# A change to a kernel

A Trainium2 kernel in raw Bass. Each change is traced through the code before it is run; then its result is given, and at the end why.

## The inputs

From the reference program:

~~~python
kernel_name = 'mk_xattn_ffn_d1_seqx_r8_5c8827'
~~~

The reference program's inputs, by name, type and shape:

~~~text
x: float32 [1, 1024, 128]
ctx_1024: float32 [1, 6404, 128]
L0_xattn_w_cq: float32 [128]
L0_xattn_b_cq: float32 []
L0_xattn_w_c: float32 [128]
L0_xattn_b_c: float32 []
L0_xattn_w_q: float32 [128]
L0_xattn_b_q: float32 []
L0_xattn_W_l: float32 [128, 512]
L0_xattn_b_l: float32 [128]
L0_ffn_wr: float32 [128, 8]
L0_ffn_br: float32 [8]
L0_ffn_w1: float32 [8, 128, 512]
L0_ffn_b1: float32 [8, 512]
L0_ffn_w2: float32 [8, 512, 128]
L0_ffn_b2: float32 [8, 128]
~~~

## The kernel

This version passes the check below. Parts that the changes do not touch are left out, as marked.

~~~python
import concourse.bass as bass
from concourse import mybir
from contextlib import ExitStack
import math
F32 = mybir.dt.float32
F16 = mybir.dt.float16
I32 = mybir.dt.int32
ACT = mybir.ActivationFunctionType
ALU = mybir.AluOpType
AX = mybir.AxisListType
P = 128
def build(nc, x, ctxT, ctx, w_cq, w_c, w_q, b3, wlT, b_l, wr, br, w1, b1, w2, b2, out):
    N, D = x.shape
    Q = ctx.shape[0]
    E, _, F = w1.shape
    T = N // P
    QT = -(-Q // P)
    QF = Q // P
    QTAIL = Q - QF * P
    QP = QT * P
    FC = F // P
    CH = 512
    NCH = -(-Q // CH)
    GR = 2 * CH
    NG = -(-Q // GR)
    TW = GR // P
    TAILP = QP - (NG - 1) * GR
    GS = 16.0
    LIFT = 14 * math.log(2.0)
    EPS = 1e-5
    WC = E * F // (T // 2)
    NB = T + E - 1
    ROUTE_CONSTS = 17
    ROW = 2 * D + 1
    NOWHERE = 1 << 20
    RING = 3
    XRE = E * F + (F + D) + (F + D) // 2
    LAG = 4
    def cols(k, size):
        return k * size, min((k + 1) * size, Q)
    def tiles(e):
        return range(e * TW, min((e + 1) * TW, QT))
    es = ExitStack()
    with es:
        def sb(name, shape, dt=F32):
            return es.enter_context(nc.sbuf_tensor(name, shape, dt))
        def sem(name):
            return es.enter_context(nc.semaphore(name))
        c_sb = sb("c_sb", [P, T, D])
        cT = sb("cT", [P, N])
        gh = sb("gh", [P, N], F16)
        gl = sb("gl", [P, N], F16)
        stageT = sb("stageT", [P, Q])
        w1p = sb("w1p", [P, 2, E * F], F16)
        w2p = sb("w2p", [P, 2, E * F], F16)
        qTh = sb("qTh", [P, Q], F16)
        qTl = sb("qTl", [P, Q], F16)
        qn = sb("qn", [P, QT, 2, D], F16)
        S = sb("S", [P, Q])
        Pf = sb("Pf", [P, 3, GR])
        Phl = sb("Phl", [P, 3, 2, GR], F16)
        Ptail = sb("Ptail", [P, 2, TAILP], F16)
        PT = sb("PT", [P, 2 * QT, P], F16)
        a_sb = sb("a_sb", [P, N])
        g32 = a_sb
        idf = sb("idf", [P, P])
        ones = sb("ones", [P, P])
        mv = sb("mv", [P, T, 2])
        st = sb("st", [P, T, 6])
        rstd = sb("rstd", [P, T])
        sc1 = sb("sc1", [P, T])
        sc2 = sb("sc2", [P, T])
        mxp = sb("mxp", [P, NG])
        mx = sb("mx", [P, T])
        negb = sb("negb", [P, T])
        Lp = sb("Lp", [P, T * NG])
        Ls = sb("Ls", [P, 1])
        Li = sb("Li", [P, 1])
        otmp = sb("otmp", [P, D])
        vecs = sb("vecs", [P, 4])
        vecs16 = sb("vecs16", [P, 2])
        b3s = sb("b3s", [3, 1])
        b3r = sb("b3r", [3, T])
        wl = sb("wl", [P, 4, D])
        blr = sb("blr", [P, D])
        row_term = sb("row_term", [P, T])
        Mrow = sb("Mrow", [P, T])
        m1 = sb("m1", [P, 1])
        m2 = sb("m2", [1, 1])
        nM = sb("nM", [P, 1])
        eb = sb("eb", [P, T])
        es1 = sb("es1", [P, 1])
        warm = sb("warm", [P, 2])
        Bi = sb("Bi", [P, 1])
        q2c = sb("q2c", [P, 1])
        wc2 = sb("wc2", [P, D])
        wrs = sb("wrs", [P, E])
        brs = sb("brs", [P, E])
        stageN = PT[:, :, :].rearrange("p j c -> p (j c)").bitcast(F32)
        x_re = stageT[:, XRE:XRE + N].rearrange("p (t d) -> p t d", d=D)
        b12 = stageT[:, XRE + N:XRE + N + (F + D) // 2].bitcast(F16)
        pick = stageT[:, E * F:E * F + E * P // 2].bitcast(F16).rearrange("p (e w) -> p e w", w=P)
        empty = stageT[:, E * F + E * P // 2:E * F + E * P // 2 + ROW]
        before = sb("before", [P, P], F16)
        ones16 = sb("ones16", [P, P], F16)
        iota_e = sb("iota_e", [P, E])
        ints = sb("ints", [P, NB * E], I32)
        kedge = sb("kedge", [P, E, T])
        slot_no = sb("slot_no", [P, NB, E])
        tri = sb("tri", [P, E, E])
        token = sb("token", [P, T], I32)
        ids = sb("ids", [P, RING], I32)
        aT, caT = qTh[:, 0:2 * N].bitcast(F32), qTh[:, 2 * N:4 * N].bitcast(F32)
        pay = qTl[:, 0:2 * T * ROW].bitcast(F32).rearrange("p (t w) -> p t w", w=ROW)
        at = [0]
        def carve(n, dt=F32):
            at[0] += n
            return S[:, at[0] - n:at[0]].bitcast(dt) if dt != F32 else S[:, at[0] - n:at[0]]
        xblk = carve(RING * D).rearrange("p (r d) -> p r d", d=D)
        rest = carve(NB * (D + 1)).rearrange("p (b w) -> p b w", w=D + 1)
        hf = carve(RING * F).rearrange("p (r f) -> p r f", f=F)
        more = carve(E * T).rearrange("p (a b) -> p a b", b=T)
        rank = carve(T * E).rearrange("p (a b) -> p a b", b=E)
        rsc = carve(T * E).rearrange("p (a b) -> p a b", b=E)
        cand = carve(T * E).rearrange("p (a b) -> p a b", b=E)
        past = carve(NB * E).rearrange("p (a b) -> p a b", b=E)
        oneh = carve(T * E // 2, F16).rearrange("p (a b) -> p a b", b=E)
        nblk, sblk, eblk = carve(E), carve(E), carve(E)
        posf, rmx, bexpf = carve(T), carve(T), carve(NB)
        pos, bexp = carve(T, I32), carve(NB, I32)
        Pc = Phl[:, :, :, :].rearrange("p r a w -> p (r a w)")
        hp = Pc[:, 0:RING * 2 * F].rearrange("p (r a f) -> p r a f", r=RING, a=2)
        xTp = Pc[:, RING * 2 * F:RING * 2 * F + RING * 2 * P].rearrange("p (r a w) -> p r a w", r=RING, a=2)
        x2n = pay[:, :, 0:D]
        x1 = pay[:, :, D:2 * D]
        x2T = Pf[:, 0, 0:N]
        yf = stageT[:, 0:RING * D].rearrange("p (r d) -> p r d", d=D)
        yt = stageT[:, RING * D:2 * RING * D].rearrange("p (r d) -> p r d", d=D)
        x_sb = Pf[:, 0, :].rearrange("p (t d) -> p t d", d=D)
        b12f = stageT[0:40, E * F:E * F + F + D]
        b12t = stageT[0:40, E * F + F + D:E * F + F + D + (F + D) // 2].bitcast(F16)
        psS = [es.enter_context(nc.psum_tensor(f"psS{i}", [P, GR], F32)) for i in range(3)]
        psX = es.enter_context(nc.psum_tensor("psX", [P, CH], F32))
        psO = es.enter_context(nc.psum_tensor("psO", [P, CH], F32))
        psA = [psO, psX]
        x_landed = sem("x_landed")
        x_re_landed = sem("x_re_landed")
        x_re_ready = sem("x_re_ready")
        small_landed = sem("small_landed")
        qT_landed = [sem(f"qT_landed{n}") for n in range(NG)]
        qn_landed = [sem(f"qn_landed{n}") for n in range(NG)]
        qtail_landed = sem("qtail_landed")
        late_landed = sem("late_landed")
        w_landed = [sem(f"w_landed{k}") for k in range(T)]
        out_landed = sem("out_landed")
        consts_ready = sem("consts_ready")
        tail_zeroed = sem("tail_zeroed")
        var_ready = sem("var_ready")
        sqrt_ready = sem("sqrt_ready")
        c_ready = sem("c_ready")
        cT_in_psum = sem("cT_in_psum")
        g_ready = sem("g_ready")
        vecs16_ready = sem("vecs16_ready")
        cT_ready = sem("cT_ready")
        late_g_ready = sem("late_g_ready")
        late_gh_ready = sem("late_gh_ready")
        late_gl_ready = sem("late_gl_ready")
        qTh_ready = sem("qTh_ready")
        qTl_ready = sem("qTl_ready")
        qTl_pool_ready = sem("qTl_pool_ready")
        qnh_ready = sem("qnh_ready")
        qn_ready = sem("qn_ready")
        scores_in_psum = sem("scores_in_psum")
        scores_out = sem("scores_out")
        max_parts = sem("max_parts")
        negb_ready = sem("negb_ready")
        exp_done = sem("exp_done")
        pT_landed = [sem(f"pT_landed{e}") for e in range(NG)]
        high_done = sem("high_done")
        low_done = sem("low_done")
        low_pool_done = sem("low_pool_done")
        pv_done = sem("pv_done")
        o_small = sem("o_small")
        o_out = sem("o_out")
        row_term_in_psum = sem("row_term_in_psum")
        row_term_ready = sem("row_term_ready")
        m1_ready = sem("m1_ready")
        m1T_in_psum = sem("m1T_in_psum")
        m2_ready = sem("m2_ready")
        top_in_psum = sem("top_in_psum")
        nM_ready = sem("nM_ready")
        eb_ready = sem("eb_ready")
        q2c_in_psum = sem("q2c_in_psum")
        wc2_ready = sem("wc2_ready")
        aT_in_psum = sem("aT_in_psum")
        caT_ready = sem("caT_ready")
        z_in_psum = sem("z_in_psum")
        x2n_ready = sem("x2n_ready")
        x2T_in_psum = sem("x2T_in_psum")
        x2T_ready = sem("x2T_ready")
        router_in_psum = sem("router_in_psum")
        chosen_ready = sem("chosen_ready")
        ranks_in_psum = sem("ranks_in_psum")
        dve_chain = sem("dve_chain")
        route_consts = sem("route_consts")
        w_high = sem("w_high")
        w_low = sem("w_low")
        b12_landed = sem("b12_landed")
        b12_ready = sem("b12_ready")
        empty_ready = sem("empty_ready")
        slots_emptied = sem("slots_emptied")
        tokens_ready = sem("tokens_ready")
        experts_ready = sem("experts_ready")
        pos_ready = sem("pos_ready")
        rows_sent = sem("rows_sent")
        x_blk_landed = [sem(f"x_blk_landed{i}") for i in range(RING)]
        rest_landed = sem("rest_landed")
        xT_in_psum = sem("xT_in_psum")
        xT_high = sem("xT_high")
        xT_low = sem("xT_low")
        h_in_psum = sem("h_in_psum")
        gelu_done = sem("gelu_done")
        h_high = sem("h_high")
        h_low = sem("h_low")
        y_in_psum = sem("y_in_psum")
        y_part = sem("y_part")
        y_ready = sem("y_ready")
        y_landed = [sem(f"y_landed{i}") for i in range(RING)]
        xs = nc.dram_tensor("rows_by_expert", [NB * P, ROW], F32).ap()
        block = es.enter_context(nc.Block())
        psH = [psS[i][:, 0:CH] for i in range(RING)]
        psY = [psS[i][:, CH:CH + 2 * D] for i in range(RING)]
        psXT = [psX, psO, psX]
        H = T // 2
        GROUPS = ((0, H), (H, T - 1), (T - 1, T))
        TURNS = ((0, H), (H, T - 2), (T - 2, T - 1), (T - 1, T))
        aT_psum = [psS[2][:, 0:CH], psS[2][:, CH:GR], psS[2][:, CH:GR], psO[:, 0:P]]
        z_psum = [psS[0][:, 0:CH], psS[1][:, 0:CH], psO[:, P:P + D]]
        x2T_psum = [psS[2][:, 0:CH], psS[2][:, CH:GR]]
        cT_psum = [psO, psX]
        router_psum = psS[0][:, CH:CH + T * E]
        rank_psum, count_psum = psS[0][:, 0:T * E], psS[1][:, 0:E]
        POOL_LOW = (0, 2, 5)
        DVE_LOW = [n for n in range(NG) if n not in POOL_LOW]
        def ctx_rows(n):
            j0, j1 = n * 8, min(n * 8 + 8, QT)
            return stageN[:, j0 * D:j1 * D].rearrange("p (j d) -> p j d", d=D), j0, j1
        LOW_POOL = (3,)
        LOW_DVE = [e for e in range(NG) if e not in LOW_POOL]
        def wait_low(eng, t, e):
            if isinstance(t, int) and t == T - 1:
                eng.wait_ge(low_done, t * len(LOW_DVE) + e + 1)
            elif e in LOW_POOL:
                eng.wait_ge(low_pool_done, t * len(LOW_POOL) + LOW_POOL.index(e) + 1)
            else:
                eng.wait_ge(low_done, t * len(LOW_DVE) + LOW_DVE.index(e) + 1)
        def piece(e):
            n, w = len(tiles(e)), cols(e, GR)[1] - e * GR
            buf = Phl[:, e % 3, :, :] if e < NG - 1 else Ptail[:, :, :]
            return (buf.rearrange("p a w -> p (a w)"), buf[:, 0, 0:w], buf[:, 1, 0:w],
                    PT[:, 2 * e * TW:2 * e * TW + 2 * n, :])
        @block.sync
        def _(sp):
            sp.dma_start(x_sb[:, :, :], x.rearrange("(t p) d -> p t d", p=P)).then_inc(x_landed, 16)
            for n in range(NG):
                a, b = cols(n, GR)
                sp.dma_start(stageT[:, a:b], ctxT[:, a:b]).then_inc(qT_landed[n], 16)
            for n in range(NG):
                j0, j1 = n * 8, min(n * 8 + 8, QF)
                sp.dma_start(stageN[:, j0 * D:j1 * D].rearrange("p (j d) -> p j d", d=D),
                             ctx[j0 * P:j1 * P, :].rearrange("(j p) d -> p j d", p=P)).then_inc(qn_landed[n], 16)
            sp.wait_ge(tail_zeroed, 1)
            sp.dma_start(stageN[0:QTAIL, QF * D:QT * D], ctx[QF * P:Q, :]).then_inc(qtail_landed, 16)
            sp.dma_start(wl[:, :, :], wlT.rearrange("(k p) o -> p k o", p=P)).then_inc(late_landed, 16)
            sp.wait_ge(qTl_ready, len(DVE_LOW))
            sp.wait_ge(qTl_pool_ready, len(POOL_LOW))
            def load_w1(k):
                n = E // H
                sp.dma_start(stageT[:, k * WC:(k + 1) * WC].rearrange("p (e f) -> p e f", f=F),
                             w1[k * n:(k + 1) * n].rearrange("e h f -> h e f")).then_inc(w_landed[k], 16)
            def load_w2(k):
                n = E // H
                sp.wait_ge(w_low, k + 1)
                sp.dma_start(stageT[:, k * WC:(k + 1) * WC].rearrange("p (e k d) -> p e k d", k=FC, d=D),
                             w2[k * n:(k + 1) * n].rearrange("e (k p) d -> p e k d", p=P)).then_inc(w_landed[H + k], 16)
            sp.dma_start(x_re, x.rearrange("(t p) d -> p t d", p=P)).then_inc(x_re_landed, 16)
            for r in (0, 32):
                sp.dma_start(b12f[r:r + E, 0:F], b1).then_inc(b12_landed, 16)
                sp.dma_start(b12f[r:r + E, F:F + D], b2).then_inc(b12_landed, 16)
            load_w1(0)
            load_w1(1)
            def transpose(t, e, has_prev):
                wait_low(sp, t, e)
                if has_prev:
                    sp.wait_ge(pv_done, (t - 1) * NG + e + 1)
                else:
                    sp.wait_ge(qn_ready, e + 1)
                src, _, _, dst = piece(e)
                sp.dma_start_transpose(dst, src).then_inc(pT_landed[e], 16)
            for t in range(T):
                for e in range(NG):
                    transpose(t, e, t > 0)
                    if e == 2 and t < 2:
                        load_w1(t + 2)
                    elif e == 2 and t < 2 + H:
                        load_w2(t - 2)
                if 1 <= t <= NB // RING:
                    sp.wait_ge(empty_ready, 2)
                    sp.dma_start(xs[(t - 1) * RING * P:t * RING * P, :].rearrange("(k p) w -> p k w", p=P),
                                 empty[:, :].unsqueeze(1).broadcast_to([P, RING, ROW])).then_inc(slots_emptied, 16)
            sp.wait_ge(rows_sent, 16 * T)
            for i in range(RING):
                sp.dma_start(xblk[:, i, :], xs[i * P:(i + 1) * P, 0:D]).then_inc(x_blk_landed[i], 16)
            sp.dma_start(rest[:, :, :],
                         xs.rearrange("(b p) w -> p b w", p=P)[:, :, D:ROW]).then_inc(rest_landed, 16)
            with sp.Fori(0, NB // RING - 1) as k:
                for i in range(RING):
                    sp.wait_ge(xT_in_psum, k * RING + i + 1)
                    sp.dma_start(xblk[:, i, :],
                                 xs[bass.ds((k * RING + RING + i) * P, P), 0:D]).then_inc(x_blk_landed[i], 16)
        NSMALL = 6
        NLATE = 2
        @block.gpsimd
        def _(pool):
            nc.gpsimd.memset(idf[:, :], 0.0).then_inc(consts_ready, 1)
            nc.gpsimd.memset(ones[:, :], 1.0).then_inc(consts_ready, 1)
            pool.wait_ge(consts_ready, 2)
            nc.gpsimd.affine_select(out=idf[:, :], in_=idf[:, :], compare_op=ALU.not_equal, fill=1.0, base=0,
                                    pattern=[[-1, P]], channel_multiplier=1).then_inc(consts_ready, 1)
            nc.gpsimd.memset(stageN[:, QF * D:QT * D], 0.0).then_inc(tail_zeroed, 1)
            nc.gpsimd.memset(Ptail[:, :, :], 0.0).then_inc(consts_ready, 1)
            for n in POOL_LOW:
                a, b = cols(n, GR)
                pool.wait_ge(qTh_ready, n + 1)
                nc.gpsimd.tensor_tensor(qTl[:, a:b], stageT[:, a:b], qTh[:, a:b],
                                        ALU.subtract).then_inc(qTl_pool_ready, 1)
            for n in range(NG):
                pool.wait_ge(qnh_ready, n + 1)
                src, j0, j1 = ctx_rows(n)
                nc.gpsimd.tensor_tensor(qn[:, j0:j1, 1, :], src, qn[:, j0:j1, 0, :],
                                        ALU.subtract).then_inc(qn_ready, 1)
            pool.wait_ge(late_gh_ready, 1)
            nc.gpsimd.tensor_tensor(gl[:, CH:N], g32[:, CH:N], gh[:, CH:N], ALU.subtract).then_inc(late_gl_ready, 1)
            step = [0]
            def then(ins):
                step[0] += 1
                ins.then_inc(route_consts, 1)
                pool.wait_ge(route_consts, step[0])
            def numbers(dst, n, pattern, base=0):
                then(nc.gpsimd.iota(ints[:, 0:n], pattern=pattern, base=base, channel_multiplier=0))
                then(nc.gpsimd.tensor_copy(dst, ints[:, 0:n]))
            numbers(iota_e[:, :], E, [[1, E]])
            numbers(kedge[:, :, :].rearrange("p e k -> p (e k)"), E * T, [[0, E], [P, T]])
            numbers(slot_no[:, :, :].rearrange("p b e -> p (b e)"), NB * E, [[P, NB], [0, E]])
            then(nc.gpsimd.memset(tri[:, :, :], float(P)))
            then(nc.gpsimd.affine_select(out=tri[:, :, :], in_=tri[:, :, :], compare_op=ALU.is_gt, fill=0.0, base=0,
                                         pattern=[[1, E], [-1, E]], channel_multiplier=0))
            then(nc.gpsimd.memset(ones16[:, :], 1.0))
            then(nc.gpsimd.affine_select(out=before[:, :], in_=ones16[:, :], compare_op=ALU.is_gt, fill=0.0, base=0,
                                         pattern=[[1, P]], channel_multiplier=-1))
            then(nc.gpsimd.iota(token[:, :], pattern=[[P, T]], base=0, channel_multiplier=1))
            def low_piece(t, e):
                pool.wait_ge(high_done, t * NG + e + 1)
                _, hi, lo, _ = piece(e)
                nc.gpsimd.tensor_tensor(lo, Pf[:, e % 3, 0:hi.shape[1]], hi, ALU.subtract).then_inc(low_pool_done, 1)
            for e in LOW_POOL:
                low_piece(0, e)
            pool.wait_ge(b12_landed, 64)
            then(nc.gpsimd.memset(b12[:, :], 0.0))
            then(nc.gpsimd.tensor_copy(b12[0:E, :], b12f[0:E, :]))
            then(nc.gpsimd.tensor_copy(b12t[32:32 + E, :], b12f[32:32 + E, :]))
            nc.gpsimd.tensor_tensor(b12[32:32 + E, :], b12f[32:32 + E, :], b12t[32:32 + E, :],
                                    ALU.subtract).then_inc(b12_ready, 1)
            pool.wait_ge(b12_ready, 1)
            nc.gpsimd.memset(empty[:, :], 0.0).then_inc(empty_ready, 1)
            pool.wait_ge(empty_ready, 1)
            nc.gpsimd.iota(empty[:, 2 * D:ROW].bitcast(I32), pattern=[[0, 1]], base=NOWHERE,
                           channel_multiplier=0).then_inc(empty_ready, 1)
            then(nc.gpsimd.memset(pick[:, :, :], 0.0))
            for r in (0, 32):
                then(nc.gpsimd.affine_select(out=pick[:, :, :], in_=pick[:, :, :], compare_op=ALU.not_equal, fill=1.0,
                                             base=-r, pattern=[[-1, E], [0, P]], channel_multiplier=1))
            def split(n):
                parts, at = (w1p, n * WC) if n < H else (w2p, (n - H) * WC)
                src = stageT[:, at:at + WC]
                pool.wait_ge(w_landed[n], 16)
                nc.gpsimd.tensor_copy(parts[:, 0, at:at + WC], src).then_inc(w_high, 1)
                pool.wait_ge(w_high, n + 1)
                nc.gpsimd.tensor_tensor(parts[:, 1, at:at + WC], src, parts[:, 0, at:at + WC],
                                        ALU.subtract).then_inc(w_low, 1)
            for e in LOW_POOL:
                low_piece(1, e)
            pool.wait_ge(x_re_landed, 16)
            pool.wait_ge(small_landed, 16 * NSMALL)
            nc.gpsimd.tensor_tensor(x_re, x_re, blr[:, :].unsqueeze(1).broadcast_to([P, T, D]),
                                    ALU.add).then_inc(x_re_ready, 1)
            split(0)
            for t in range(2, T - 1):
                for e in LOW_POOL:
                    low_piece(t, e)
                split(t - 1)
            split(T - 2)
            split(T - 1)
            pool.wait_ge(x2n_ready, T)
            nc.gpsimd.tensor_copy(pay[:, :, 2 * D:ROW].bitcast(I32), token[:, :].unsqueeze(2)).then_inc(tokens_ready, 1)
            pool.wait_ge(tokens_ready, 1)
            pool.wait_ge(slots_emptied, 16 * (NB // RING))
            pool.wait_ge(pos_ready, 1)
            for t in range(T):
                pool.indirect_dma_start(out=xs, out_offset=bass.IndirectOffsetOnAxis(ap=pos[:, t:t + 1], axis=0),
                                        in_=pay[:, t, :], in_offset=None).then_inc(rows_sent, 16)
            for b in range(NB):
                i = b % RING
                pool.wait_ge(y_ready, b + 1)
                pool.indirect_dma_start(out=out, out_offset=bass.IndirectOffsetOnAxis(ap=ids[:, i:i + 1], axis=0),
                                        in_=yf[:, i, :], in_offset=None, bounds_check=N - 1,
                                        oob_is_err=False).then_inc(y_landed[i], 16)
            for i in range(RING):
                pool.wait_ge(y_landed[i], 16 * (NB // RING))
        @block.scalar
        def _(act):
            for i, v in enumerate((w_cq, w_q, w_c)):
                act.dma_start(vecs[:, i:i + 1], v.rearrange("(p o) -> p o", o=1)).then_inc(small_landed, 16)
            act.dma_start(b3s[:, :], b3.rearrange("(p o) -> p o", o=1)).then_inc(small_landed, 16)
            act.dma_start(blr[:, :], b_l.rearrange("(o d) -> o d", o=1).broadcast_to([P, D])).then_inc(small_landed, 16)
            act.dma_start(brs[:, :], br.rearrange("(o d) -> o d", o=1).broadcast_to([P, E])).then_inc(small_landed, 16)
            act.dma_start(wrs[:, :], wr).then_inc(late_landed, 16)
            def deviation(n, t0, t1):
                act.wait_ge(var_ready, n)
                nc.scalar.activation(sc1[:, t0:t1], sc2[:, t0:t1], ACT.Sqrt).then_inc(sqrt_ready, 1)
            deviation(1, 0, T)
            for n in range(NG):
                a, b = cols(n, GR)
                act.wait_ge(qT_landed[n], 16)
                nc.scalar.copy(qTh[:, a:b], stageT[:, a:b]).then_inc(qTh_ready, 1)
            for n in range(NG):
                act.wait_ge(qn_landed[n], 16)
                if n == NG - 1:
                    act.wait_ge(qtail_landed, 16)
                src, j0, j1 = ctx_rows(n)
                nc.scalar.copy(qn[:, j0:j1, 0, :], src).then_inc(qnh_ready, 1)
            act.wait_ge(cT_in_psum, 2)
            act.wait_ge(g_ready, 2)
            for h in range(2):
                nc.scalar.copy(cT[:, h * CH:(h + 1) * CH], cT_psum[h][:, :]).then_inc(cT_ready, 1)
            act.wait_ge(vecs16_ready, 1)
            nc.scalar.activation(g32[:, CH:N], cT_psum[1][:, :], ACT.Identity, bias=vecs16[:, 1:2],
                                 scale=vecs16[:, 0:1]).then_inc(late_g_ready, 1)
            act.wait_ge(late_g_ready, 1)
            nc.scalar.copy(gh[:, CH:N], g32[:, CH:N]).then_inc(late_gh_ready, 1)
            def exp_piece(t, e):
                a, b = cols(e, GR)
                if e == 0:
                    act.wait_ge(negb_ready, t + 1)
                if e >= 3:
                    wait_low(act, t, e - 3)
                elif not isinstance(t, int):
                    wait_low(act, t - 1, (NG - 1, 4, 5)[e])
                nc.scalar.activation(Pf[:, e % 3, 0:b - a], S[:, a:b], ACT.Exp, bias=negb[:, bass.ds(t, 1)],
                                     accum_out=Lp[:, bass.ds(t * NG + e, 1)]).then_inc(exp_done, 1)
            def high(t, e, has_prev):
                act.wait_ge(exp_done, t * NG + e + 1)
                if e == NG - 1 and has_prev:
                    act.wait_ge(pT_landed[e], 16 * t)
                elif e == NG - 1:
                    act.wait_ge(consts_ready, 4)
                elif e >= 3:
                    act.wait_ge(pT_landed[e - 3], 16 * (t + 1))
                elif has_prev:
                    act.wait_ge(pT_landed[e + 3], 16 * t)
                _, hi, _, _ = piece(e)
                nc.scalar.copy(hi, Pf[:, e % 3, 0:hi.shape[1]]).then_inc(high_done, 1)
            def step(t, has_prev):
                for e in range(NG):
                    exp_piece(t, e)
                    high(t, e, has_prev)
            step(0, False)
            with act.Fori(1, T - 1) as t:
                step(t, True)
            for e in range(NG):
                exp_piece(T - 1, e)
                high(T - 1, e, True)
                if e == 2:
                    act.wait_ge(nM_ready, 1)
                    nc.scalar.activation(eb[:, :], Mrow[:, :], ACT.Exp, bias=nM[:, :],
                                         accum_out=es1[:, :]).then_inc(eb_ready, 1)
            act.wait_ge(eb_ready, 1)
            nc.scalar.activation(warm[:, 0:1], es1[:, :], ACT.Sqrt)
            deviation(2, 0, H)
            deviation(3, H, T)
            nc.scalar.activation(warm[:, 1:2], es1[:, :], ACT.Gelu)
            def x_high(b, i):
                act.wait_ge(xT_in_psum, b + 1)
                if not isinstance(b, int) or b >= RING:
                    act.wait_ge(h_in_psum, b - RING + 1)
                nc.scalar.copy(xTp[:, i, 0, :], psXT[i][:, 0:P]).then_inc(xT_high, 1)
            def hidden(b, i):
                act.wait_ge(h_in_psum, b + 1)
                if not isinstance(b, int) or b >= RING:
                    act.wait_ge(h_low, b - RING + 1)
                    act.wait_ge(y_in_psum, b - RING + 1)
                nc.scalar.activation(hf[:, i, :], psH[i], ACT.Gelu).then_inc(gelu_done, 1)
                act.wait_ge(gelu_done, b + 1)
                nc.scalar.copy(hp[:, i, 0, :], hf[:, i, :]).then_inc(h_high, 1)
            for i in range(RING):
                x_high(i, i)
            hidden(0, 0)
            hidden(1, 1)
            with act.Fori(0, NB // RING - 1) as k:
                for i in range(RING):
                    x_high(k * RING + RING + i, i)
                    hidden(k * RING + 2 + i, (2 + i) % RING)
            hidden(NB - 1, (NB - 1) % RING)
        @block.vector
        def _(dve):
            chain = [0]
            def link(ins):
                chain[0] += 1
                ins.then_inc(dve_chain, 1)
                dve.wait_ge(dve_chain, chain[0])
            norms = [0]
            def statistics(src, t0, t1):
                for t in range(t0, t1):
                    last = nc.vector.bn_stats(out=st[:, t, :], in_=src[:, t, :])
                link(last)
                for t in range(t0, t1):
                    last = nc.vector.bn_aggr(out=mv[:, t, :], in_=st[:, t, :])
                link(last)
# ... lines 529 to 543 left out
            normalise(x_sb, c_sb, 0, T, c_ready)
            dve.wait_ge(small_landed, 16 * NSMALL)
            nc.vector.tensor_scalar(vecs16[:, :], vecs[:, 0:2], GS, None, ALU.mult).then_inc(vecs16_ready, 1)
            dve.wait_ge(vecs16_ready, 1)
# ... lines 548 to 553 left out
            def low_qT(n):
                a, b = cols(n, GR)
                dve.wait_ge(qTh_ready, n + 1)
                nc.vector.tensor_tensor(qTl[:, a:b], stageT[:, a:b], qTh[:, a:b],
                                        ALU.subtract).then_inc(qTl_ready, 1)
            def scores(u, n, has_prev):
                a, b = cols(n, GR)
                dve.wait_ge(scores_in_psum, u * NG + n + 1)
                if has_prev:
                    dve.wait_ge(exp_done, (u - 1) * NG + n + 1)
                    if n == 0:
                        dve.wait_ge(negb_ready, u)
                nc.vector.tensor_scalar(out=S[:, a:b], in0=psS[n % 3][:, 0:b - a], scalar1=1.0 / GS, scalar2=None,
                                        op0=ALU.mult, op1=ALU.max,
                                        accum_out=mxp[:, n:n + 1]).then_inc(scores_out, 1)
            def row_max(u):
                dve.wait_ge(scores_out, (u + 1) * NG)
                nc.vector.tensor_reduce(out=mx[:, bass.ds(u, 1)], in_=mxp[:, :], axis=AX.X,
                                        op=ALU.max).then_inc(max_parts, 1)
                dve.wait_ge(max_parts, u + 1)
                nc.vector.tensor_scalar(negb[:, bass.ds(u, 1)], mx[:, bass.ds(u, 1)], -1.0, LIFT,
                                        ALU.mult, ALU.add).then_inc(negb_ready, 1)
            def low(t, e):
                if e in LOW_POOL and not (isinstance(t, int) and t == T - 1):
                    return
                dve.wait_ge(high_done, t * NG + e + 1)
                _, hi, lo, _ = piece(e)
                nc.vector.tensor_tensor(lo, Pf[:, e % 3, 0:hi.shape[1]], hi, ALU.subtract).then_inc(low_done, 1)
            def attended(t, odd):
                nc.vector.tensor_reduce(out=Ls[:, :], in_=Lp[:, bass.ds(t * NG, NG)], axis=AX.X,
                                        op=ALU.add).then_inc(o_small, 1)
                dve.wait_ge(o_small, 3 * t + 1)
                nc.vector.reciprocal(Li[:, :], Ls[:, :]).then_inc(o_small, 1)
                dve.wait_ge(o_small, 3 * t + 2)
                dve.wait_ge(pv_done, (t + 1) * NG)
                nc.vector.tensor_scalar(otmp[:, :], psA[odd][:, 0:D], Li[:, :], None, ALU.mult).then_inc(o_small, 1)
                dve.wait_ge(o_small, 3 * t + 3)
                nc.vector.scalar_tensor_tensor(out=a_sb[:, bass.ts(t, D)], in0=psA[odd][:, D:2 * D], scalar=Li[:, :],
                                               in1=otmp[:, :], op0=ALU.mult, op1=ALU.add).then_inc(o_out, 1)
            def step(t, odd, has_prev, has_next):
                for e in range(NG):
                    if e == LAG and has_prev:
                        attended(t - 1, 1 - odd)
                    if has_next:
                        scores(t + 1, e, True)
                    low(t, e)
                if has_next:
                    row_max(t + 1)
# ... lines 602 to 614 left out
            def transposed(g):
                t0, t1 = TURNS[g]
                a, b = t0 * P, t1 * P
                dve.wait_ge(scores_in_psum, T * NG)
                dve.wait_ge(aT_in_psum, g + 1)
                link(nc.vector.tensor_copy(aT[:, a:b], aT_psum[g][:, 0:b - a]))
                nc.vector.tensor_tensor(caT[:, a:b], aT[:, a:b], cT[:, a:b], ALU.mult).then_inc(caT_ready, 1)
            def residual(g):
                dve.wait_ge(x_re_ready, 1)
                t0, t1 = GROUPS[g]
                dve.wait_ge(z_in_psum, g + 1)
                dve.wait_ge(scores_in_psum, T * NG)
                link(nc.vector.tensor_tensor(x1[:, t0:t1, :],
                                             z_psum[g][:, 0:(t1 - t0) * D].rearrange("p (t d) -> p t d", d=D),
                                             x_re[:, t0:t1, :], ALU.add))
            def router_operand(h):
                dve.wait_ge(x2T_in_psum, h + 1)
                nc.vector.tensor_copy(x2T[:, h * H * P:(h + 1) * H * P], x2T_psum[h][:, :]).then_inc(x2T_ready, 1)
# ... lines 633 to 650 left out
            link(nc.vector.tensor_tensor(q2c[:, :], psS[0][:, CH:CH + 1], Bi[:, :], ALU.mult))
            dve.wait_ge(late_landed, 16 * NLATE)
            nc.vector.scalar_tensor_tensor(out=wc2[:, :], in0=wl[:, 3, :], scalar=q2c[:, :], in1=wl[:, 0, :],
                                           op0=ALU.mult, op1=ALU.add).then_inc(wc2_ready, 1)
# ... lines 655 to 700 left out
            def x_low(b, i):
                dve.wait_ge(xT_high, b + 1)
                nc.vector.tensor_tensor(xTp[:, i, 1, :], psXT[i][:, 0:P], xTp[:, i, 0, :],
                                        ALU.subtract).then_inc(xT_low, 1)
            def hidden_low(b, i):
                dve.wait_ge(h_high, b + 1)
                nc.vector.tensor_tensor(hp[:, i, 1, :], hf[:, i, :], hp[:, i, 0, :], ALU.subtract).then_inc(h_low, 1)
            def finish(b, i):
                dve.wait_ge(y_in_psum, b + 1)
                nc.vector.tensor_tensor(yt[:, i, :], psY[i][:, 0:D], rest[:, bass.ds(b, 1), 0:D], ALU.add)\
                    .then_inc(y_part, 1)
                dve.wait_ge(y_part, b + 1)
                nc.vector.tensor_copy(ids[:, i:i + 1], rest[:, bass.ds(b, 1), D:D + 1].bitcast(I32))
                nc.vector.tensor_tensor(yf[:, i, :], psY[i][:, D:2 * D], yt[:, i, :], ALU.add).then_inc(y_ready, 1)
# ... lines 715 to 734 left out
        def _(pe):
# ... lines 736 to 770 left out
            def row_terms():
                pe.wait_ge(cT_ready, 2)
                pe.wait_ge(late_g_ready, 1)
                nc.tensor.matmul(psX[:, 0:T], ones[0:3, :], b3r[:, :], start=True, stop=False, skip_group_check=True)
                for t in range(T):
                    last = nc.tensor.matmul(psX[:, t:t + 1], cT[:, t * P:(t + 1) * P], vecs[:, 2:3],
                                            start=False, stop=(t == T - 1), skip_group_check=True)
                last.then_inc(row_term_in_psum, 1)
            def step(t, odd, has_prev, has_next):
                for e in range(NG):
                    if not has_prev and e == LAG:
                        row_terms()
                    if has_next:
                        for c in range(2 * e, min(2 * e + 2, NCH)):
                            scores(t + 1, c, True)
                    if e >= LAG:
                        weighted(t, odd, e - LAG, has_prev)
                    elif has_prev:
                        weighted(t - 1, 1 - odd, NG - LAG + e, True)
# ... lines 790 to 803 left out
            def turn_a(g):
                t0, t1 = TURNS[g]
                pe.wait_ge(o_out, t1)
                if g == 2:
                    pe.wait_ge(caT_ready, 2)
                for t in range(t0, t1):
                    last = nc.tensor.transpose(aT_psum[g][:, (t - t0) * P:(t - t0 + 1) * P],
                                               a_sb[:, t * D:(t + 1) * D], idf[:, :])
                last.then_inc(aT_in_psum, 1)
            def linear_a(g):
                t0, t1 = TURNS[g]
                pe.wait_ge(caT_ready, g + 1)
                if g < 2:
                    pe.wait_ge(nM_ready, 1)
                pe.wait_ge(late_landed, 16 * NLATE)
                for t in range(t0, t1):
                    k = t // H if t < T - 1 else 2
# ... lines 821 to 825 left out
            def linear_c(g):
                t0, t1 = GROUPS[g]
                pe.wait_ge(wc2_ready, 1)
                for t in range(t0, t1):
                    last = nc.tensor.matmul(z_psum[g][:, (t - t0) * D:(t - t0 + 1) * D], cT[:, t * P:(t + 1) * P],
                                            wc2[:, :], start=False, stop=(t == t1 - 1), skip_group_check=True)
                last.then_inc(z_in_psum, 1)
            def turn_x2(h):
                pe.wait_ge(x2n_ready, (h + 1) * H)
                for t in range(h * H, (h + 1) * H):
                    last = nc.tensor.transpose(x2T_psum[h][:, (t - h * H) * P:(t - h * H + 1) * P], x2n[:, t, :],
                                               idf[:, :])
                last.then_inc(x2T_in_psum, 1)
            def router(h):
                pe.wait_ge(x2T_ready, h + 1)
                for t in range(h * H, (h + 1) * H):
                    last = nc.tensor.matmul(router_psum[:, t * E:(t + 1) * E], x2T[:, t * P:(t + 1) * P], wrs[:, :],
                                            start=True, stop=True)
                if h == 1:
                    last.then_inc(router_in_psum, 1)
# ... lines 846 to 891 left out
            def turn(lap, i):
                pe.wait_ge(x_blk_landed[i], 16 * (lap + 1))
                b = lap * RING + i
                ago = (1, 3, 2)[i]
                if not isinstance(b, int) or b >= ago:
                    pe.wait_ge(xT_low, b - ago + 1)
                nc.tensor.transpose(psXT[i][:, 0:P], xblk[:, i, :], idf[:, :]).then_inc(xT_in_psum, 1)
            expert_reg = [pe.alloc_register(f"expert{j}") for j in range(RING + 2)]
            def experts(b, n):
                pe.reg_load(expert_reg[0:n], bexp[0:1, bass.ds(b, n)])
                return [pe.snap(r, min_val=0, max_val=E - 1) for r in expert_reg[0:n]]
            def up(b, i, e, fresh):
# ... lines 904 to 907 left out
                for f in range(FC):
                    dst = psH[i][:, f * P:(f + 1) * P]
                    w_h, w_l = (w1p[:, a, bass.ds(e * F + f * P, P)] for a in range(2))
                    nc.tensor.matmul(dst, w_h, xTp[:, i, 0, :], start=True, stop=False)
                    nc.tensor.matmul(dst, w_h, xTp[:, i, 1, :], start=False, stop=False)
                    nc.tensor.matmul(dst, w_l, xTp[:, i, 0, :], start=False, stop=False)
                    last = nc.tensor.matmul(dst, b12[:, f * P:(f + 1) * P],
                                            pick[:, bass.ds(e, 1), :].rearrange("p o w -> p (o w)"),
                                            start=False, stop=True)
                last.then_inc(h_in_psum, 1)
            def down(b, i, e, fresh):
# ... lines 919 to 921 left out
                for f in range(FC):
                    nc.tensor.matmul(psY[i].rearrange("p (a d) -> p a d", a=2), hp[:, i, 0, f * P:(f + 1) * P],
                                     w2p[:, :, bass.ds(e * F + f * P, P)],
                                     start=(f == 0), stop=False, skip_group_check=True)
                    nc.tensor.matmul(psY[i][:, 0:D], hp[:, i, 1, f * P:(f + 1) * P],
                                     w2p[:, 0, bass.ds(e * F + f * P, P)],
                                     start=False, stop=False, skip_group_check=True)
# ... lines 929 to 953 left out
def kernel(**inputs):
# ... lines 955 to 978 left out
    args = [nc.dram_tensor(k, v.shape, _mybir.dt.from_np(v.dtype), kind="ExternalInput").ap()
            for k, v in arrays.items()]
    args.append(nc.dram_tensor("out_x", arrays["in_x"].shape, _mybir.dt.float32, kind="ExternalOutput").ap())
# ... lines 982 to 985 left out
~~~

## The check

Each version is built for the chip and then run in the instruction-level simulator with its race detector on. The run must end, and the outputs must be finite and agree with the reference within bounds. A version can fail by a data race, a semaphore race, a deadlock, NaN or inf, wrong values, a read of memory that it has not written, or a refusal by the build. The simulator fills memory that was never written with NaN and refuses most reads of bytes that still belong to an earlier tile. The race detector takes semaphore waits and drains, with what follows from them, as order. Queue order serves between TensorE's matmuls and transposes, except in the row-tile case below; on another engine it does not order a compute instruction's write after an earlier compute instruction's read, whatever the distance. It also counts as data races, when nothing orders them, two engines on one PSUM bank and 32-partition quadrant, reads included; two matmuls from different row tiles of one tiling mode into one bank and quadrant; and two Pool instructions in which different Q7 cores both read or both write the same 16 partitions, the cores being counted from each operand's start partition. A wait on an engine's compute instruction covers its earlier compute instructions. Most reads of SBUF or PSUM bytes last written under another tensor's name are refused, padding included.

## Change 1, to the kernel above

~~~diff
--- before.py
+++ after.py
@@ -245,7 +245,7 @@
         def ctx_rows(n):
             j0, j1 = n * 8, min(n * 8 + 8, QT)
             return stageN[:, j0 * D:j1 * D].rearrange("p (j d) -> p j d", d=D), j0, j1
-        LOW_POOL = (3,)
+        LOW_POOL = (4,)
         LOW_DVE = [e for e in range(NG) if e not in LOW_POOL]
         def wait_low(eng, t, e):
             if isinstance(t, int) and t == T - 1:
~~~

### Trace

1. The diff has one hunk: `LOW_POOL = (3,)` becomes `LOW_POOL = (4,)`. `LOW_DVE` is derived from it, as are `wait_low`, the Pool `low_piece` calls and the early return in DVE's `low`. The buffers touched are Pf slot `e % 3`, the low half of Phl slot `e % 3`, and the counts of `low_done` and `low_pool_done`.

2. Sizes. `(NG - 1, 4, 5)[e]` names the last users of Pf slots 0, 1 and 2, and `Pf[:, e % 3, ...]` gives slot 0 to pieces 0, 3, 6, so NG = 7. cT of N columns is filled by two CH halves, so N = 1024 and T = 8. `LOW_DVE` was [0,1,2,4,5,6] and is now [0,1,2,3,5,6]. Piece 3 (slot 0) goes to DVE, and piece 4 (slot 1) goes to Pool.

3. Do the counts still agree? Pool runs `low_piece` for t = 0, then 1, then `range(2, T - 1)` = 2..6: seven increments, with the value t+1 after t. `wait_low` asks `t * 1 + 0 + 1`, which matches. DVE makes six increments per t for 0..6, so piece 3 at t = 0 brings 4 and `LOW_DVE.index(3) + 1` is 4. At t = 7 DVE takes all seven pieces, and the int branch asks 42 + e + 1. The counts agree.

4. Does Pool form a cycle? `low_piece(0, 4)` needs high(0,4), which needs `pT_landed[1]`, a DVE piece. Later ones have the same form. Between them Pool waits for `b12_landed`, `x_re_landed`, `small_landed` and weight loads. `split(1)` needs `load_w1(1)`, issued before the transposes; `split(4)`, after low_piece(5,4), needs `load_w2(0)`, issued at t = 2 once w_low is 1. No cycle appears in these lines.

5. Are the operands legal? Pool reads Pf and the high part and writes the low part, all in SBUF. Piece 4 is not the last piece, so it is a full GR wide and uses Phl slot 1, as piece 3 used slot 0. The instruction form is unchanged.

6. Who protects Pf slot 1 within a pass? exp(t,4) waits `wait_low(act, t, 1)`, a DVE piece. The next writer after piece 4 is exp(t+1, 1). Inside `act.Fori(1, T - 1)`, t is symbolic, so `elif not isinstance(t, int): wait_low(act, t - 1, (NG - 1, 4, 5)[e])` applies. For e = 1 that waits `low_pool_done >= t`: at t = 1 the value 1, at t = 6 the value 6, meaning low_piece(5,4) is over. Those trips close.

7. Does the last pass have that wait? The loop covers t = 1..6. For t = 7 the code calls `exp_piece(T - 1, e)` with a Python int. At e = 1 neither `if e >= 3` nor `elif not isinstance(t, int)` holds, so exp(7,1) issues no low wait. It writes Pf[:, 1, :], which Pool's low_piece(6,4) reads.

8. Can another wait supply the order? exp(7,0) waits `negb_ready >= 8`, made by DVE's row_max(7) at the end of the t = 6 step. This covers DVE's earlier instructions, among them the t = 6 lows of pieces 5 and 6, and formerly piece 4. It no longer covers piece 4, because `low` returns early for it. The printed DVE waits before that point are on high_done, exp_done, scores_in_psum, pv_done and its own semaphores; none is on Pool's low of (6,4).

9. Could transposes carry it? high(7,0), before exp(7,1), waits `pT_landed[3]` at 16*7. SP issued the transpose of (6,3) before its `wait_low` for (6,4), so its landing says nothing of piece 4. high(6,4), high(6,5) and high(6,6) wait for pT_landed[1] and [2] of pass 6 and pT_landed[6] of pass 5. `pT_landed[4]` at 112, which would carry it, is asked by high(7,1), after exp(7,1). PE's step at t = 6 reaches only `weighted(6, e - LAG)` for pieces 0, 1, 2, so scores for pass 7 do not depend on piece 4's transpose either.

10. Why did Pool's piece 3 need no such line? exp(6,6) waited `wait_low(act, 6, 3)` inside the loop, before slot 0 was used at t = 7. Piece 4 has no later user of slot 1 in its own pass, since pieces 1 and 4 are the only ones. Parts of scores and weighted and the DVE loop driver are left out; the verdict rests on the printed waits.

11. Weighing: the counts and loop trips hold, but ACT's exp(7,1) write of Pf slot 1 is unordered with Pool's low_piece(6,4) read. The detector goes by semaphore order, so this is reported even if Pool happens to finish early. Corrupted values would be possible only on some timings. The forecast is a data race in SBUF.

Verdict before the run: it fails with a data race (chance of passing: 4 in 100).

### Result

The version failed with a data race.

~~~text
RaceCondition: Single-core race (core 0)
WRITE(Pf) without proper synchronization with prior op READ(Pf) which is Pool instruction #59, but this WRITE is only synchronized with Pool instructions through #56.
Prior Instruction I-427 :  PL TensorTensor wait:S[high_done]>=47 out=[dt.float16@Phl_set+3072:[[6144, 128], [1, 1024]]] in=[dt.float32@Pf_set+1024:[[3072, 128], [1, 1024]], dt.float16@Phl_set+2048:[[6144, 128], [1, 1024]]] op=AluOpType.subtract  update:S[low_pool_done]++1
Current Instruction I-730 : ACT Activation out=[dt.float32@Pf_set+1024:[[3072, 128], [1, 1024]], dt.float32@Lp_set+50:[[56, 128], [1, 1]]] in=[dt.float32@S_set+1024:[[6404, 128], [1, 1024]], dt.float32@negb_set+7:[[8, 128], [1, 1]], 1, 0] func=ActivationFunctionType.Exp  update:S[exp_done]++1
~~~

## Trying a fix

Step 7 found it: I-730 is exp(7,1) writing Pf slot 1 at +1024, and Pool #59, I-427 with `high_done` >= 47, is `low_piece(6, 4)`. ACT is synchronized only through Pool #56; the wait it lacks is `low_pool_done` >= 7.

~~~diff
--- before.py
+++ after.py
@@ -455,5 +455,5 @@
                 if e >= 3:
                     wait_low(act, t, e - 3)
-                elif not isinstance(t, int):
+                elif not isinstance(t, int) or t > 0:
                     wait_low(act, t - 1, (NG - 1, 4, 5)[e])
                 nc.scalar.activation(Pf[:, e % 3, 0:b - a], S[:, a:b], ACT.Exp, bias=negb[:, bass.ds(t, 1)],
~~~

For t = 7 the integer branch of `exp_piece` now waits before pieces 0, 1 and 2: `low_done` >= 42, `low_pool_done` >= 7 and `low_done` >= 41. All three counts belong to pass 6, whose highs ACT issued earlier, so no cycle arises; t = 0 still skips. Phl slot 1 is covered by `pT_landed[4]` at 112. The remaining risk is a second fault in left-out lines, which seems small. Chance of passing: 93 in 100.

The patched version passed the check.

The run confirms that no other failure lay behind this race; the patched version was not run on a chip. The patch cures the fault and keeps piece 4 on Pool. Only the added wait at piece 1 supplies new order: those at pieces 0 and 2 repeat what `negb_ready` >= 8 already gives. What it gives up is any overlap of `exp_piece(T - 1, 1)` with `low_piece(6, 4)`, which was the race itself.

## Why change 1 failed

The deciding rule is the check's semaphore order: a write on one engine must come after another engine's read through waits, and a wait on one engine's instruction covers only that engine's earlier ones and what they waited for. Before the change, DVE's own queue, seen through `negb_ready`, protected slot 1 at the last pass. The Trainium skill's architecture page calls engines independent processors and unsynchronised access to the same memory a real hazard, so on a chip values could come out wrong if Pool runs late.

The trace in hindsight. Steps 7 and 8 decided it. Step 7 holds, and so does the conclusion of step 8; its list of printed DVE waits is incomplete, since it leaves out `small_landed` and `qTh_ready`, which do not bear on piece 4. The message's #56 fits `low_piece(5, 4)`, the last Pool read ordered, since two instructions of `split(4)` lie between it and #59. Step 9 closes the transpose route. The failing run settles the doubt left by the unprinted parts of `scores` and `weighted`: they bring no order here. The patched version ran to the end with the same `LOW_POOL`, which bears out the counts and loop trips of steps 3, 4 and 6.

To carry over. When a piece of a ring moves from one engine to another, check each reuse of its slot, the unrolled last pass included, for order after the new engine's access, by a wait on that engine or through another one that has waited for it. A wait that covered the old engine's queue serves only if that queue had itself come after the new engine's access through waits.
